# A change to a kernel

A Trainium2 kernel in raw Bass. Each change is traced through the code before it is run; then its result is given, and at the end why.

## The inputs

The reference program's inputs, by name, type and shape:

~~~text
x: float32 [8, 128, 128]
cond_1024: float32 [8, 128]
fside_Bx1x1024x16_0: float32 [8, 1, 128, 16]
L0_cond_router_W: float32 [256, 8]
L0_cond_router_bias: float32 [8]
L0_cond_w1: float32 [128, 256]
L0_cond_w3: float32 [128, 256]
L0_cond_w2: float32 [256, 128]
L0_cond_W1e: float32 [8, 128, 128]
L0_cond_W2e: float32 [8, 128, 128]
L0_ffn_router_w: float32 [8, 128]
L0_ffn_w1: float32 [128, 1536]
L0_ffn_w2: float32 [1536, 128]
L1_cond_W_z: float32 [128, 128]
L1_cond_U_z: float32 [128, 128]
L1_cond_C_z: float32 [128, 128]
L1_cond_b_z: float32 [128]
L1_cond_W_r: float32 [128, 128]
L1_cond_U_r: float32 [128, 128]
L1_cond_C_r: float32 [128, 128]
L1_cond_b_r: float32 [128]
L1_cond_W: float32 [128, 128]
L1_cond_U: float32 [128, 128]
L1_cond_C: float32 [128, 128]
L1_cond_b: float32 [128]
L1_ffn_W1: float32 [8, 128, 512]
L1_ffn_b1: float32 [8, 512]
L1_ffn_W2: float32 [8, 512, 128]
L1_ffn_b2: float32 [8, 128]
L1_ffn_gate_w: float32 [128, 8]
L1_ffn_gate_b: float32 [8]
L1_ffn_temperature: float32 []
L2_cond_W: float32 [128, 128]
L2_cond_fc_bias: float32 [128]
L2_ffn_gate_w: float32 [128, 8]
L2_ffn_gate_b: float32 [8]
L2_ffn_w1: float32 [8, 128, 512]
L2_ffn_b1: float32 [8, 512]
L2_ffn_w2: float32 [8, 512, 128]
L2_ffn_b2: float32 [8, 128]
L3_cond_Wx: float32 [128, 128]
L3_cond_Wh: float32 [128, 128]
L3_cond_b: float32 [128]
L3_ffn_P_w: float32 [64, 128]
L3_ffn_U1: float32 [12, 64]
L3_ffn_U2: float32 [12, 64]
L3_ffn_U3: float32 [12, 64]
L3_ffn_W1: float32 [12, 512, 128]
L3_ffn_W2: float32 [12, 128, 512]
L3_ffn_b2: float32 [12, 128]
~~~

## The kernel

This version passes the check below. Parts that the changes do not touch are left out, as marked.

~~~python
from contextlib import ExitStack
import concourse.bass as bass
from concourse import mybir
F32 = mybir.dt.float32
F32R = mybir.dt.float32r
ALU = mybir.AluOpType
ACT = mybir.ActivationFunctionType
AX = mybir.AxisListType
P = 128
B, T, D = 8, 128, 128
CT = 32
CHUNKS = T // CT
N = CT * B
TILES = N // P
E = 8
E3 = 12
NR3 = 3
F = 512
Q = F // P
R = 16
DA = 64
LU = E * Q // 2
RSQRT2 = 0.5 ** 0.5
TILE_M = 32
L0_EARLY = "C0 C1 C2 C3 F0 F1 F2 F3 F4 F5 C4 C5".split()
L0_LATE = "C0 C1 C2 C3 C4 C5 F0 F1 F2 F3 F4 F5".split()
L0_UNITS = [("C", i, 0) for i in range(6)]
for k in range(1, CHUNKS):
    for u in L0_LATE if k == CHUNKS - 1 else L0_EARLY:
        L0_UNITS += [(u[0], int(u[1]), k if u[0] == "C" else k - 1)]
L0_UNITS += [("F", i, CHUNKS - 1) for i in range(6)]
HOLD = 4
MID_SLOT = 7
PACE = 4, 8, 20, 24, 28
REST_C = 4
GRU_SLOT = L0_UNITS.index(("F", 5, 0)) + 5
def layer_units(stream, k, first=0, last=LU):
    return [(stream, i, k) for i in range(first, last)]
UNITS = L0_UNITS[:-HOLD] + layer_units("A", 0) + L0_UNITS[-HOLD:]
UNITS += layer_units("B", 0, 0, LU - HOLD)
for k in range(1, CHUNKS):
    UNITS += layer_units("A", k) + layer_units("B", k - 1, LU - HOLD)
    UNITS += layer_units("B", k, 0, LU - HOLD if k < CHUNKS - 1 else LU)
SLOTS = len(UNITS) + 2
AT = {u: n for n, u in enumerate(UNITS)}
A_START = AT["A", 0, 0]
C3 = AT["A", 0, CHUNKS - 1]
SIG_SLOT = [AT["C", 5, k] + 5 for k in range(CHUNKS)]
SIG_SLOT[2] = AT["C", 5, CHUNKS - 1] + 1
SIG_LATE = SIG_SLOT[1]
GELU_AGAIN = AT["F", 5, 1]
W1_SLOTS = [AT[stream, i, k] for k in (1, 2) for stream, i in zip("AAABBB", (7, 10, 13, 6, 7, 10))]
SETS = {0: 2, 4: 2, 8: 2, 12: 1, 14: 1}
# ... lines 54 to 59 stand in the diff
    return u[0] in "CF" and u[:2] != ("C", 0) or u[0] in "AB" and u[1] in SET_ENDS
DOWNS = [n for n, u in enumerate(UNITS) if fills_y(u)]
def filled_by(stream, i, k):
    return DOWNS.index(AT[stream, min(end for end in SET_ENDS if end >= i), k])
def gru_steps(n):
    if n >= A_START:
        return [n - A_START + CT] if n - A_START < (CHUNKS - 1) * CT else []
    return []
def beat(n, quarter):
    g = 4 * (n - GRU_SLOT) + quarter
    if not GRU_SLOT <= n < A_START or g // 3 >= CT or g % 3 == 2:
# ... lines 71 to 77 stand in the diff
W2_LATE = 6
B2_STEP = 12
L3_WIDE = 8
AHEAD = [C3 + CT - 3 + j for j in range(E3 // 2)]
def x_early(n):
    stream, i, k = unit(n)
    return [("logits0", k)] if (stream, i) == ("A", 0) else [("logits1", k)] if (stream, i) == ("B", 0) else []
def x_mid(n):
    names = [(name, unit(n - lag)[2]) for name, lag, place in (
        ("c", 4, ("C", 5)), ("f", 4, ("F", 5)), ("logits", 5, ("C", 5)), ("sum0", BIAS_LAG, ("A", 0)),
        ("sum1", BIAS_LAG, ("B", 0))) if unit(n - lag)[:2] == place]
    return names
def x_late(n):
    names = [("mid", m) for m in range(3) if n == MID_SLOT + m // 2]
    names += [("zp", unit(n - 3)[2])] if unit(n - 3)[:2] == ("A", LU - 1) else []
    names += [("mid", 3)] if n == MID_SLOT + 4 else []
    names += [("score", 0)] if n == L3_SCORE else []
    return names
X = []
for n in range(SLOTS):
    X += x_early(n) + x_mid(n) + x_late(n)
L3_UPS = [(e, q) for e in range(L3_WIDE) for q in range(Q)]
L3_UPS += [(e, 2 * half + h) for half in range(2) for h in range(2) for e in range(L3_WIDE, E3)]
L3_STEPS_FIRST = (1 + L3_UPS.index((E3 - 1, 1))) // 3
M_PRO, M_L3 = 2, 2
Y_L3 = 2 * E3 // 4
def down_groups(c):
    groups = [(i, e, 4) for i in range(TILES) for e in range(0, E3, 4)]
    return groups[:-1] + [(TILES - 1, E3 - 4, 2), (TILES - 1, E3 - 2, 2)] if c == CHUNKS - 1 else groups
def m_of(*name):
    return M_PRO + X.index(name)
U0_L3 = len(UNITS)
Y0_L3 = len(DOWNS)
M0_L3 = M_PRO + len(X)
def routed(l, k):
    return 2 * k + l + 1 + ((l, k) == (1, CHUNKS - 1))
def at(start, n):
    return slice(start, start + n)
def made_by_act(n):
    return sum(stream in "FAB" or stream == "C" and i > 1 for stream, i, c in UNITS[:n + 1])
class OwnOrder:
    def __init__(self, engine, sem):
        self.engine, self.sem, self.n = engine, sem, 0
    def __call__(self, instruction):
        instruction.then_inc(self.sem, 1)
        self.n += 1
        self.engine.wait_ge(self.sem, self.n)
def adaln_ffn_program(nc, a, out):
    with ExitStack() as ctx:
# ... lines 127 to 137 left out
        earlier = sb("earlier", [P, E3, E3])
# ... lines 139 to 144 left out
        rnn_w = sb("rnn_w", [P, 2, D])
# ... lines 146 to 161 left out
        product = sb("product", [P, 2 * N])
        h3 = sb("h3", [P, B + T * B])
        xT = h3[:, B:]
        x3 = sb("x3", [P, T * B])
        x_in = x3[:, :].rearrange("p (b d) -> p b d", b=B)
        x1 = sb("x1", [P, T * B])
# ... lines 168 to 249 left out
        comb_x = sb("comb_x", [P, T * B // P * E])
# ... lines 251 to 267 left out
        def mix_places(l, c):
            if (l, c) == (0, 0):
                places = (x3[:, 0:2 * N], 2), (x3[:, 2 * N:], 2), (l3_cmp_a[:, 0:3 * N], 3), (z1m, 1)
# ... lines 271 to 290 left out
        ZR = psum("ZR")
# ... lines 292 to 308 left out
        gru_zr, gru_gates, gru_rh = sem("gru_zr"), sem("gru_gates"), sem("gru_rh")
# ... lines 310 to 325 left out
        rnn_pre, rnn_h = sem("rnn_pre"), sem("rnn_h")
# ... lines 327 to 362 left out
        late_loads += [
# ... lines 364 to 366 left out
            (rnn_w[:, 0, :], a["L3_cond_Wx"]),
            (rnn_w[:, 1, :], a["L3_cond_Wh"]),
# ... lines 369 to 381 left out
        def _(sp):
            x_by_step = a["x"].rearrange("b t d -> t b d")
            sp.dma_start(x_in[0:CT, :, :], x_by_step[0:CT, :, :]).then_inc(ld_x[0], 16)
            sp.dma_start(x_in[CT:T, :, :], x_by_step[CT:T, :, :]).then_inc(ld_x[1], 16)
# ... lines 386 to 442 left out
            load_w2(0, AT["A", 7, CHUNKS - 1] + 1)
            for third in (1, 2):
                load_w2(third, AT["A", LU - 1, CHUNKS - 1] + 1 + 3 * (third - 1))
# ... lines 446 to 477 left out
        def _(pool):
# ... lines 479 to 512 left out
            g = T * B // P - TILES
# ... lines 514 to 532 left out
            def gru_keep_of(step):
# ... lines 534 to 536 left out
                pool.wait_ge(gru_gates, 2 * step + 2)
# ... lines 538 to 550 left out
            for step in range(T):
# ... lines 552 to 554 left out
            pool.wait_ge(y_full, DOWNS.index(AT["F", 5, CHUNKS - 1]) + 1)
# ... lines 556 to 567 left out
                pool.wait_ge(l3_hid_hi, 2 * c + half + 1)
                nc.gpsimd.tensor_tensor(out=hid3[1][:, half, :], in0=gated[:, half, :], in1=hid3[0][:, half, :],
                                        op=ALU.subtract).then_inc(l3_hid_all, 1)
            for j in POOL_FIRST:
                scaled_low(0, j)
            for c in range(CHUNKS - 1):
                for half in range(2):
                    hidden_low(c, half)
                for j in range(E3 // 2):
                    scaled_low(c + 1, j)
            for half in range(2):
                hidden_low(CHUNKS - 1, half)
        @block.scalar
        def _(sc):
            sc.dma_start(l0_w13[:, 0, :], a["L0_cond_w1"]).then_inc(ld_w13[0], 16)
            sc.dma_start(l0_w13[:, 1, :], a["L0_cond_w3"]).then_inc(ld_w13[1], 16)
            sc.wait_ge(ident_made, 1)
            nc.scalar.activation(table[:, :], ident[:, 0:1], ACT.Tanh)
            def load_small(loads):
                for dst, src in loads:
                    sc.dma_start(dst, src).then_inc(ld_small, 16)
            sc.wait_ge(zeros, 1)
            load_small(small_loads[:9])
            def sigmoid_c():
                sc.wait_ge(m_free, M_PRO)
                nc.scalar.activation(sig_a[:, 0:T * B // P * E], score[:, 0:T * B // P * E], ACT.Sigmoid).then_inc(l0_sig, 1)
            def mid_copies(n):
                if n == MID_SLOT + 1:
                    m = bank_of("mid", 0)
                    sc.wait_ge(m_full, m_of("mid", 0) + 1)
                    nc.scalar.activation(l2_uT[:, :], m[:, 0:P], ACT.Copy)
                    nc.scalar.activation(l2_wT[:, :], m[:, P:2 * P], ACT.Copy).then_inc(m_free, 1)
                if n == MID_SLOT + 2:
                    m = bank_of("mid", 2)
                    sc.wait_ge(m_full, m_of("mid", 2) + 1)
                    sc.wait_ge(m_free, m_of("mid", 1) + 1)
                    nc.scalar.activation(b1T[:, :], m[:, 0:2 * E * Q], ACT.Copy)
                    nc.scalar.activation(l3_uT[:, :], m[0:DA, 256:256 + NR3 * E3], ACT.Copy).then_inc(m_free, 1)
                if n == MID_SLOT + 5:
                    sc.wait_ge(m_full, m_of("mid", 3) + 1)
                    sc.wait_ge(m_free, m_of("mid", 3))
                    nc.scalar.activation(l3_sT[:, :], bank_of("mid", 3)[:, 0:NR3 * E3], ACT.Copy).then_inc(m_free, 1)
            def gru_gates_of(step):
                sc.wait_ge(gru_zr, 2 * step + 1)
                nc.scalar.activation(zr_s[:, 1, :], HH[:, at(step % CT * B, B)], ACT.Tanh, scale=0.5).then_inc(gru_gates, 1)
                sc.wait_ge(gru_zr, 2 * step + 2)
                nc.scalar.activation(zr_s[:, 0, :], ZR[:, at(step % CT * B, B)], ACT.Tanh, scale=0.5).then_inc(gru_gates, 1)
            def gru_cand_of(step):
                sc.wait_ge(gru_hh, step + 1)
# ... lines 617 to 623 stand in the diff
                if (stream, i) == ("C", 1) or not stream:
                    return
                sc.wait_ge(u_full, n + 1)
                if (stream, i) == ("C", 0):
                    nc.scalar.activation(act[:, :], U[n % 2][:, :], ACT.Tanh, scale=0.5).then_inc(e_full, 1)
                elif stream == "C":
                    nc.scalar.activation(gated[:, n % 4, :], U[n % 2][:, :], ACT.Gelu).then_inc(ga_full, 1)
                elif stream == "F":
                    nc.scalar.activation(relu[:, i % 2, :], U[n % 2][:, :], ACT.Relu).then_inc(relu_done, 1)
                else:
                    for h in range(2):
                        col = (stream == "B") * E * Q + 2 * i + h
                        last = nc.scalar.activation(gated[:, n % 4, h * N:(h + 1) * N], U[n % 2][:, h * N:(h + 1) * N],
                                                    ACT.Gelu, bias=b1T[:, col:col + 1])
                    last.then_inc(ga_full, 1)
            def square_l0(n):
                stream, i, k = unit(n)
                if stream == "F":
                    sc.wait_ge(relu_done, k * 6 + i + 1)
                    nc.scalar.activation(gated[:, n % 4, :], relu[:, i % 2, :], ACT.Square).then_inc(ga_full, 1)
            def sigmoid_l0(n):
                if n in SIG_SLOT:
                    sc.wait_ge(m_free, m_of("logits", SIG_SLOT.index(n)) + 1)
                    nc.scalar.activation(sig_a[:, 0:TILES * E], score[:, 0:TILES * E], ACT.Sigmoid).then_inc(l0_sig, 1)
            def table_of(func):
                nc.scalar.activation(table[:, :], ident[:, 0:1], func)
            def softmax_tanh(count, n, r=R12):
                sc.wait_ge(soft_gap, count)
                nc.scalar.activation(r[1][:, 0:n], r[5][:, 0:n], ACT.Tanh, scale=0.5).then_inc(soft_tanh, 1)
            def routing(n):
                for l, stream in enumerate("AB"):
                    if unit(n - 1)[:2] == (stream, 0):
                        softmax_tanh(routed(l, unit(n - 1)[2]), TILES * E)
                if n == L3_SCORE + 2:
                    softmax_tanh(2 * CHUNKS, TILES * NR3 * E3, R3)
            def l2_input(n):
                if unit(n - 4)[:2] == ("A", LU - 1):
                    k = unit(n - 4)[2]
                    sc.wait_ge(pre_full, k + 1)
                    nc.scalar.activation(l2_in[:, :], bank_of("zp", k)[:, 0:N], ACT.Gelu).then_inc(l2_gelu, 1)
            def scaled_first_high(j):
                sc.wait_ge(weighted_full, j + 1)
                sc.wait_ge(u_full, AT["B", 2 * j + 1, CHUNKS - 1] + 1)
                nc.scalar.activation(scaled[0][:, 2 * j:2 * j + 2, :].rearrange("p e n -> p (e n)"), l3_weighted[:, j % 2, :],
                                     ACT.Copy).then_inc(scaled_hi, 1)
            def l3_high(n):
                if n - 1 in AHEAD:
                    scaled_first_high(AHEAD.index(n - 1))
                if n in W1_SLOTS:
# ... lines 673 to 702 left out
                        load_small(small_loads[9:])
                    if quarter == 3 and n == 1:
                        sigmoid_c()
                    if quarter == 3 and n not in (SIG_LATE, SIG_SLOT[2]):
                        sigmoid_l0(n)
                    if quarter == 3 and n != SIG_LATE:
                        square_l0(n)
                    if quarter == 3 and n == A_START - 1:
                        table_of(ACT.Gelu)
            for n in range(A_START, SLOTS):
                steps, rnn = gru_steps(n), rnn_steps(n)
                for step in steps:
                    gru_gates_of(step)
                    gru_cand_of(step)
                for step in rnn[:1]:
                    rnn_step(step)
                l2_input(n)
                hidden(n)
                l3_high(n - 1)
                for step in rnn[1:]:
                    rnn_step(step)
                sigmoid_l0(n)
                routing(n)
                square_l0(n)
            for n in range(SLOTS, AHEAD[-1] + 3):
                if n - 2 in AHEAD:
                    scaled_first_high(AHEAD.index(n - 2))
            def idle(*_):
                pass
            def scaled_high(c, j):
                sc.wait_ge(weighted_full, c * (E3 // 2) + j + 1)
                nc.scalar.activation(scaled[0][:, 2 * j:2 * j + 2, :].rearrange("p e n -> p (e n)"), weighted[:, j % 2, :],
                                     ACT.Copy).then_inc(scaled_hi, 1)
            def l3(c, step, route_next):
                for half in range(2):
                    for s in range(L3_STEPS_FIRST, E3 * Q // 3) if half else range(L3_STEPS_FIRST):
                        step(s)
                        if s == 7 and route_next:
                            softmax_tanh(2 * CHUNKS + c + 2, TILES * NR3 * E3, R3)
                    sc.wait_ge(u_full, U0_L3 + c * 2 + half + 1)
                    sc.wait_ge(y_full, Y0_L3 + c * Y_L3)
                    nc.scalar.activation(gated[:, half, :], U[half][:, :], ACT.Gelu).then_inc(l3_hid, 1)
                    sc.wait_ge(l3_hid, 2 * c + half + 1)
                    nc.scalar.activation(hid3[0][:, half, :], gated[:, half, :], ACT.Copy).then_inc(l3_hid_hi, 1)
                n = 0
                for j in range(E3 // 2 + 1):
                    for q in range(4 if j < E3 // 2 else 0):
                        n += 1
                        if n % 3 != 0:
# ... lines 752 to 759 stand in the diff
            for b in range(P // CT // 2, P // CT):
                sc.dma_start(out[(TILES - 1) * (P // CT) + b, T - CT:T, :],
                             acc_a[b * CT:(b + 1) * CT, TILES - 1, :]).then_inc(out_last, 16)
        @block.vector
        def _(dve):
            own = OwnOrder(dve, dve_own)
            v = nc.vector
            def tt(out, in0, in1, op):
                return v.tensor_tensor(out=out, in0=in0, in1=in1, op=op)
            def ts(out, in0, s1, op0, s2=None, op1=None):
                if op1 is None:
                    return v.tensor_scalar(out, in0, s1, None, op0)
                return v.tensor_scalar(out, in0, s1, s2, op0, op1)
            def stt(out, in0, scalar, in1, op0, op1):
                return v.scalar_tensor_tensor(out=out, in0=in0, scalar=scalar, in1=in1, op0=op0, op1=op1)
            def grp(t, g, n):
                return t[:, 0:g * n].rearrange("p (g n) -> p g n", g=g)
            def over(t, g, n):
                return t[:, 0:g].unsqueeze(2).to_broadcast([P, g, n])
            def by_tile(bank):
                return bank[:, 0:TILES * D].rearrange("p (i d) -> p i d", i=TILES)
            def pairs(t, g, n):
                return t[:, 0:g * n * n].rearrange("p (g a b) -> p g a b", g=g, a=n)
            def not_less(scores, g, n, least):
                s = grp(scores, g, n)
                return tt(pairs(least, g, n), s.unsqueeze(2).to_broadcast([P, g, n, n]),
                          s.unsqueeze(3).to_broadcast([P, g, n, n]), ALU.is_ge)
            def rank_compare(scores, g, n, room, parts=range(3)):
                least, both = [pairs(t, g, n) for t in room]
                if 0 in parts:
                    own(not_less(scores, g, n, room[0]))
                if 1 in parts:
                    own(tt(least, least, earlier[:, 0:n, 0:n].unsqueeze(1).to_broadcast([P, g, n, n]), ALU.mult))
                if 2 in parts:
                    own(tt(both, least, least.rearrange("p g a b -> p g b a"), ALU.subtract))
            def rank_mask_top(g, n, room, r=R12, parts=range(2)):
                score, sig_a, sig_b, rank, mask, gap, top, den = r
                limit = limits[:, 0:E] if n == E else limits[:, E:]
                if 0 in parts:
                    own(v.tensor_reduce(out=grp(rank, g, n), in_=pairs(room[1], g, n), axis=AX.X, op=ALU.add))
                if 1 in parts:
                    own(tt(grp(mask, g, n), grp(rank, g, n), limit.unsqueeze(1).to_broadcast([P, g, n]), ALU.is_lt))
            def softmax_gaps(g, n, r=R12):
                score, sig_a, sig_b, rank, mask, gap, top, den = r
                own(v.tensor_reduce(out=top[:, 0:g], in_=grp(score, g, n), axis=AX.X, op=ALU.max))
                tt(grp(gap, g, n), grp(score, g, n), over(top, g, n), ALU.subtract).then_inc(soft_gap, 1)
            def softmax_terms(count, g, n, r=R12):
                m = g * n
                score, sig_a, sig_b, rank, mask, gap, top, den = r
                dve.wait_ge(soft_tanh, count)
                own(ts(sig_b[:, 0:m], sig_a[:, 0:m], -1.0, ALU.mult, 1.0, ALU.add))
# ... lines 811 to 827 left out
            def gru_reset(step):
                h = h_of(step - 1)
                dve.wait_ge(gru_gates, 2 * step + 1)
# ... lines 831 to 851 left out
            v.tensor_copy(xT[:, 0:N].rearrange("d (t b) -> d b t", b=B),
                          ZR[:, 0:N].rearrange("d (b t) -> d b t", b=B)).then_inc(x_first, 1)
            for i in range(2):
                dve.wait_ge(x_turned, i + 2)
                x_part(i, at(CT, T - CT)).then_inc(x_rest, 1)
# ... lines 857 to 868 left out
            v.tensor_copy(h3[:, 0:B], condT[:, :]).then_inc(set_up, 1)
            GX = T * B // P
# ... lines 871 to 1019 left out
            def weigh(n):
# ... lines 1021 to 1026 left out
                by_expert = [t[:, cols].rearrange("p (e i t) -> p e i t", i=TILES, t=P) for t in (product, Y[j % 2])]
                tt(by_expert[0], by_expert[1], mix_of(l, k, first, SET_EXPERTS[i]), ALU.mult).then_inc(y_free, 1)
                dve.wait_ge(y_free, j + 1)
            def add_weighed(n, part):
                stream, i, k = unit(n)
                l, x = int(stream == "B"), chunk_of(x1, k)
                ends = i == LU - 1
                ins = tt(chunk_of(x3, k) if ends and l else x, x, product[:, at(part * N, N)], ALU.add)
# ... lines 1035 to 1056 left out
            LAST_ADDS = [(LU - 1, 3, weigh), (LU - 1, 3, add_first)]
# ... lines 1058 to 1065 left out
            def layer_sums(n):
                stream, i, k = unit(n - 3)
                if (stream, i) == ("A", LU - 1):
# ... lines 1069 to 1071 left out
                if (stream, i) == ("A", LU - 1):
# ... lines 1073 to 1116 left out
            def l3_gather(c):
                dve.wait_ge(rnn_h, (c + 1) * CT)
                v.tensor_copy(l3_in.rearrange("p (b t) -> p b t", b=B),
                              h3[:, at(c * N + B, N)].rearrange("p (t b) -> p b t", b=B)).then_inc(l3_ready, 1)
            def l3_residual(c):
                dve.wait_ge(summed[1], c + 1)
                v.tensor_copy(x3_c.rearrange("p (b t) -> p b t", b=B),
                              x3[:, at(c * N, N)].rearrange("p (t b) -> p b t", b=B)).then_inc(l3_ready, 1)
# ... lines 1125 to 1234 left out
            def l3(c, route_next):
                m0, y0 = M0_L3 + c * M_L3, Y0_L3 + c * Y_L3
                own(v.tensor_copy(mix2[:, :, :], comb[:, :].rearrange("p (i r e) -> p i r e", i=TILES, r=NR3)[:, :, 1, :]))
                if route_next and c:
                    l3_gather(c + 1)
                if route_next:
                    l3_scores(m0, M[1])
                    l3_compare()
                    l3_mask()
                    softmax_terms(2 * CHUNKS + 2 + c, GR, E3, R3)
                    softmax_combine(GR, E3, comb, R3)
                for e in range(W2_LATE, E3 if c == 0 else 0):
                    w2_low(e)
                sums = m0 + 1 if route_next else m0
                dve.wait_ge(m_full, sums + 1)
                if c:
                    dve.wait_ge(out_done, c * (B * 16))
                v.tensor_copy(acc_a[:, :, :], by_tile(M[0])).then_inc(m_free, 1)
                dve.wait_ge(m_free, sums + 1)
                if route_next:
                    l3_residual(c + 1)
                    l3_weights(c + 1)
                for j, (i, e0, count) in enumerate(down_groups(c)):
                    dve.wait_ge(y_full, y0 + j + 1)
                    for e4 in range(count):
                        e = e0 + e4
                        ins = stt(acc_a[:, i, :], Y[j % 2][:, e4 * D:(e4 + 1) * D], mix2[:, i, e:e + 1], acc_a[:, i, :],
                                  ALU.mult, ALU.add)
                        if e4 < count - 1:
                            own(ins)
                        else:
                            ins.then_inc(y_free, 1)
                            dve.wait_ge(y_free, y0 + j + 1)
                    late = int(c == CHUNKS - 2)
                    if route_next and j >= late:
                        l3_scale(c + 1, j - late)
                if c == CHUNKS - 2:
                    l3_scale(c + 1, E3 // 2 - 1)
            for c in range(CHUNKS):
                l3(c, c < CHUNKS - 1)
        @block.tensor
        def _(pe):
            def mm(out, lhsT, rhs, start=True, stop=True, shared=False):
# ... lines 1278 to 1284 left out
            def tmm(out, lhsT, rhs, start=True, stop=True, shared=False):
                cols = lhsT.shape[-1]
                if width == whole:
                    return mm(out, lhsT, rhs, start, stop, shared)
                for col in range(0, cols, width):
                    part = at(col, min(width, cols - col))
                    last = mm(out[part, :], lhsT[:, part], rhs, start, stop, shared)
# ... lines 1292 to 1296 left out
            def mm3(out, lhsT, rhs, first, last, shared=False):
                mm(out, lhsT[0], rhs[0], first, False, shared)
                mm(out, lhsT[1], rhs[0], False, False, shared)
                return mm(out, lhsT[0], rhs[1], False, last, shared)
# ... lines 1301 to 1308 left out
            def keep_busy(products):
                for _ in range(products):
                    mm(HH[:, 0:P], ident[:, :], ident[:, :])
# ... lines 1312 to 1314 left out
            for b in range(B):
                last = nc.tensor.transpose(ZR[:, at(b * CT, CT)], x_in[0:CT, b, :], ident[0:CT, 0:CT])
            last.then_inc(x_turned, 1)
            keep_busy(4)
            def turn_rest():
                pe.wait_ge(ld_x[1], 16)
                for i in range(2):
                    for b in range(4):
                        last = nc.tensor.transpose(Y[i][:, b * T:(b + 1) * T], x_in[:, 4 * i + b, :], ident[:, :])
                    last.then_inc(x_turned, 1)
            def router_c():
                pe.wait_ge(ld_first, 16 * FIRST)
                pe.wait_ge(consts, 4)
                tmm(M[0][:, 0:B], cond[:, :], ident[0:B, 0:B])
                tmm(M[0][:, B:B + 3 * E + 1], ones_row[:, 0:P], rows[:, :])
                tmm(M[0][:, 64:64 + E], l0f_rw_in[:, :], ident[0:E, 0:E]).then_inc(m_full, 1)
                pe.wait_ge(x_rest, 2)
                rows_again = [l0_rw[:, half, :].unsqueeze(1).to_broadcast([P, P // E, E]) for half in range(2)]
                for i in range(T * B // P):
                    tmm(M[1][:, at(i * E, P)], xT[:, i * P:(i + 1) * P], rows_again[0])
                pe.wait_ge(set_up, 1)
                last = tmm(M[1][:, at(T * B // P * E, P)], cond_tok[:, :], rows_again[1])
                last.then_inc(m_full, 1)
            def bank(*name):
                wait_m(m_of(*name))
                return bank_of(*name)
            def later_set_up():
                pe.wait_ge(ld_small, 16 * SMALL)
                m = bank("mid", 0)
                turn(m[:, 0:P], l2_v[:, :])
                turn(m[:, P:2 * P], l2_w_in[:, :]).then_inc(m_full, 1)
                m = bank("mid", 1)
                pe.wait_ge(set_up, 2)
                tmm(m[0:40, 0:3 * D], cond_tok[:, 0:40], gru_c[:, :]).then_inc(m_full, 1)
            def address_set_up():
                m = bank("mid", 2)
                tmm(m[:, 0:2 * E * Q], b1_in[:, :], ident[0:2 * E * Q, 0:2 * E * Q])
                tmm(m[0:DA, 256:256 + NR3 * E3], l3_u_in[:, :], ident[0:NR3 * E3, 0:NR3 * E3]).then_inc(m_full, 1)
            def score_set_up():
                pe.wait_ge(m_free, m_of("mid", 2) + 1)
                m = bank("mid", 3)
                tmm(m[:, 0:NR3 * E3], l3_p_in[:, :], l3_uT[:, :]).then_inc(m_full, 1)
            def gru_inputs(chunk):
                for g, bank in ((0, ZR[:, 0:N]), (1, HH[:, 0:N]), (2, HH[:, N:2 * N])):
                    tmm(bank, pair_w[:, g * D:(g + 1) * D].bitcast(F32), sel_pair[:, :].bitcast(F32), g != 2, False, True)
                    tmm(bank, gru_w[:, g, :], x1[:, at(chunk * N, N)], False, False, True)
            def gru_gates_of(step):
                if step == 0:
                    pe.wait_ge(gru_scaled, 1)
                else:
                    pe.wait_ge(gru_h, step)
                if step == 0:
                    pe.wait_ge(pair_ready, 1)
                if step % CT == 0:
                    pe.wait_ge(m_free, m_of("f", step // CT) + 1)
# ... lines 1370 to 1388 stand in the diff
                    pe.wait_ge(silu_done, k + 1)
                elif (stream, i) == ("C", 1):
                    pe.wait_ge(gd_full, k + 1)
                else:
                    pe.wait_ge(ga_full, made_by_act(n))
            def project(n, halves=(0, 1)):
                stream, i, k = unit(n)
                if not stream:
                    return
                if 0 in halves:
                    project_waits(n)
                for h in halves:
                    u = U[n % 2][:, h * N:(h + 1) * N]
                    if stream in "AB":
                        cols = at((2 * i + h) % Q * P, P)
                        last = tmm(u, up[stream == "B"][:, i // 2, cols], (l1_x, l2_x)[stream == "B"][:, :])
                    elif stream == "F":
                        last = tmm(u, l0f_up[:, at((2 * i + h) * P, P)], c0[k % 2][:, :])
                    else:
                        w = l0_w13[:, i, h * P:(h + 1) * P] if i < 2 else l0_up[:, 2 * (i - 2) + h, :]
                        last = tmm(u, w, xT[:, k * N:(k + 1) * N])
                if 1 in halves:
                    last.then_inc(u_full, 1)
            def project_waits(n):
                stream, i, k = unit(n)
                if n in (0, 1):
                    pe.wait_ge(ld_w13[n], 16)
                if n == 0:
                    pe.wait_ge(x_first, 1)
                if n == 2:
                    pe.wait_ge(ld_l0, 16 * L0_LOADS)
                if (stream, i, k) == ("F", 0, 0):
                    pe.wait_ge(ld_l0f, 16 * L0F_LOADS)
                if (stream, i) == ("F", 0):
                    pe.wait_ge(m_free, m_of("c", k) + 1)
                if (stream, i) == ("A", 0):
                    pe.wait_ge(l1_split, 2 * (k + 1))
                if (stream, i) == ("B", 0):
                    pe.wait_ge(m_free, m_of("zp", k) + 1)
                if stream in "AB" and (i, k) == (0, 0):
                    pe.wait_ge(ld_up[stream == "B"], 16 * (E // 2))
                if n >= 2:
                    wait_hidden(n - 2)
            def down_layer(n):
                stream, i, k = unit(n)
                j = filled_by(stream, i, k)
                cols = at(i // 2 % 2 * N if i < 12 else 0, N)
                pe.wait_ge(ga_full, made_by_act(n))
                if i in SETS:
# ... lines 1438 to 1520 left out
            def l2_pre(n):
                if unit(n - 4)[:2] == ("A", LU - 1):
# ... lines 1523 to 1525 left out
            def l2_inner(n):
                if unit(n - 3)[:2] == ("A", LU - 1):
                    k = unit(n - 3)[2]
                    m, x = bank("zp", k), x1[:, at(k * N, N)]
                    tmm(m[:, 0:N], pair_w[:, 3 * D:].bitcast(F32), sel_pair[:, :].bitcast(F32), True, False, True)
                    pe.wait_ge(summed[0], k + 1)
                    tmm(m[:, 0:N], l2_wT[:, :], x, False, False, True)
                    tmm(m[:, N:], l2_v[:, :], x, False, True, True).then_inc(m_full, 1)
            def idle(*_):
                pass
            def l3_scores(c, idx, bank, product):
                pe.wait_ge(l3_ready, 2 * c + 1)
                wait_m(idx)
                for i in range(TILES):
                    last = product(bank[:, i * NR3 * E3:(i + 1) * NR3 * E3], l3_in[:, i * P:(i + 1) * P], l3_sT[:, :])
                last.then_inc(m_full, 1)
            def l3_first(n):
                if n == L3_SCORE:
                    l3_scores(0, m_of("score", 0), bank_of("score", 0), tmm)
            for n in range(A_START):
                if n == GRU_SLOT:
                    use_columns(tiled)
                for quarter in range(4):
                    gates, cand_step = beat(n, quarter)
                    if gates is not None:
                        gru_gates_of(gates)
                    if cand_step is not None:
                        gru_cand_of(cand_step)
                    if quarter < 2:
                        project(n, (quarter,))
                    else:
                        if quarter == 2:
                            sums_l0(n)
                        down(n - 2, (quarter - 2,))
                if n == 0:
                    turn_rest()
                if n == 1:
                    router_c()
                if n == MID_SLOT:
                    later_set_up()
                if n == MID_SLOT + 1:
                    address_set_up()
                if n == MID_SLOT + 4:
                    score_set_up()
            for n in range(A_START, SLOTS):
                rnn = rnn_steps(n)
                for step in gru_steps(n):
                    gru_gates_of(step)
                logits(n)
                project(n)
# ... lines 1576 to 1581 stand in the diff
                sums_l0(n)
                layer_bias(n)
                l2_pre(n)
                down(n - 2)
                for step in rnn[1:]:
                    rnn_step(step, tmm)
                l2_inner(n)
                l3_first(n)
            def l3(c, step, route_next):
                m0, y0 = M0_L3 + c * M_L3, Y0_L3 + c * Y_L3
                for n, (e, q) in enumerate(L3_UPS, 1):
                    if e % 2 == q == 0:
                        if c:
                            pe.wait_ge(scaled_all, (c - 1) * (E3 // 2) + len(POOL_FIRST) + e // 2 + 1)
                        else:
                            pe.wait_ge(*low_of(e // 2))
                    last = mm3(U[q // 2][:, q % 2 * N:(q % 2 + 1) * N], [w[:, e, q * P:(q + 1) * P] for w in l3_up],
                               [x[:, e, :] for x in scaled], e == q % 2 == 0, e == E3 - 1, True)
                    if q % 2 == 1 and e == E3 - 1:
                        last.then_inc(u_full, 1)
                    if n % 3 == 0:
                        step(n // 3 - 1)
                    if n == 8 and route_next:
                        l3_scores(c + 1, m0, M[1], mm)
                pe.wait_ge(l3_ready, 2 * c + 2)
                wait_m(m0 + 1 if route_next else m0)
                pe.wait_ge(third_ready, c + 1)
                for i in range(TILES):
                    mm(M[0][:, i * D:(i + 1) * D], dwT_third[:, i * P:(i + 1) * P], l3_b2[:, :], True, False)
                    last = mm(M[0][:, i * D:(i + 1) * D], x3_c[:, i * P:(i + 1) * P], ident[:, :], False, True)
                last.then_inc(m_full, 1)
                n = 0
                for j, (i, e0, count) in enumerate(down_groups(c)):
                    pe.wait_ge(y_free, y0 + j - 1)
                    if c == i == 0:
                        pe.wait_ge(w2_split, e0 + count)
                    for q in range(2 * Q):
                        hid, w = (hid3[0], (0, 1)) if q < Q else (hid3[1], (0,))
                        if j == 0 and q % 2 == 0:
                            pe.wait_ge(l3_hid_hi if q < Q else l3_hid_all, 2 * c + q % Q // 2 + 1)
                        b = q % Q
                        hid = hid[:, b // 2, (b % 2) * N + i * P:(b % 2) * N + (i + 1) * P]
                        for side in w:
                            last = mm(Y[j % 2][:, 0:count * D].rearrange("p (e d) -> p e d", e=count), hid,
                                      l3_dn[side][:, at(e0, count), b, :], q == side == 0, q == 2 * Q - 1)
                        if q == 2 * Q - 1:
                            last.then_inc(y_full, 1)
                        if q % 2 == 1:
                            n += 1
# ... lines 1631 to 1639 stand in the diff
        "L0_cond_w2", "L0_cond_W1e", "L0_cond_W2e", "L0_ffn_router_w", "L0_ffn_w1", "L0_ffn_w2", "L1_cond_W_z",
        "L1_cond_U_z", "L1_cond_C_z", "L1_cond_b_z", "L1_cond_W_r", "L1_cond_U_r", "L1_cond_C_r", "L1_cond_b_r",
        "L1_cond_W", "L1_cond_U", "L1_cond_C", "L1_cond_b", "L1_ffn_W1", "L1_ffn_b1", "L1_ffn_W2", "L1_ffn_b2",
        "L1_ffn_gate_w", "L1_ffn_gate_b", "L1_ffn_temperature", "L2_cond_W", "L2_cond_fc_bias", "L2_ffn_gate_w",
        "L2_ffn_gate_b", "L2_ffn_w1", "L2_ffn_b1", "L2_ffn_w2", "L2_ffn_b2", "L3_cond_Wx", "L3_cond_Wh", "L3_cond_b",
        "L3_ffn_P_w", "L3_ffn_U1", "L3_ffn_U2", "L3_ffn_U3", "L3_ffn_W1", "L3_ffn_W2", "L3_ffn_b2"]
def kernel(**inputs):
    import numpy as np
    import concourse.bacc as bacc
    from concourse.bass_utils import run_bass_kernel_spmd
    nc = bacc.Bacc("TRN2", target_bir_lowering=False, num_devices=1, dynamic_dma_scratch_size=1024)
    arrays, aps = {}, {}
    for name in _INS:
        arr = np.atleast_1d(np.ascontiguousarray(inputs[name]))
        arrays[name + "_dram"] = arr
        aps[name] = nc.dram_tensor(name + "_dram", arr.shape, F32, kind="ExternalInput").ap()
    out = nc.dram_tensor("out_dram", (B, T, D), F32, kind="ExternalOutput").ap()
    adaln_ffn_program(nc, aps, out)
    result = run_bass_kernel_spmd(nc, [arrays], core_ids=[0])
    return result.results[0]["out_dram"]
~~~

## The check

Each version is built for the chip and then run in the instruction-level simulator with its race detector on. The run must end, and the outputs must be finite and agree with the reference within bounds. A version can fail by a data race, a semaphore race, a deadlock, NaN or inf, wrong values, a read of memory that it has not written, or a refusal by the build. The simulator fills memory that was never written with NaN and refuses most reads of bytes that still belong to an earlier tile.

## Change 1, to the kernel above

~~~diff
--- before.py
+++ after.py
@@ -54,6 +54,7 @@
 SET_ENDS = [i + 2 * experts - 1 for i, experts in SETS.items()]
 SET_EXPERTS = {i + 2 * experts - 1: experts for i, experts in SETS.items()}
 BIAS_LAG = 7
+RNN_AGAIN = AT["B", LU - 1, CHUNKS - 2] + 4
 def unit(n):
     return UNITS[n] if 0 <= n < len(UNITS) else ("", 0, 0)
 def fills_y(u):
@@ -71,7 +72,16 @@
         return None, None
     return (g // 3, None) if g % 3 == 0 else (None, g // 3)
 def rnn_steps(n):
-    return [2 * (n - C3), 2 * (n - C3) + 1] if C3 <= n < C3 + CT else []
+    if C3 - CT <= n < C3:
+        return [n - (C3 - CT)]
+    if C3 <= n < C3 + CT // 2:
+        return [CT + 2 * (n - C3), CT + 2 * (n - C3) + 1]
+    if RNN_AGAIN <= n < len(UNITS):
+        return [2 * (CT + n - RNN_AGAIN), 2 * (CT + n - RNN_AGAIN) + 1]
+    return []
+def rnn_place(step):
+    return at((N if step // CT % 2 == 0 else 0) + step % CT * B, B)
+RNN_L3 = 2 * (CT + len(UNITS) - RNN_AGAIN)
 L3_SCORE, L3_DW = [C3 + CT // 2 + i for i in (0, 8)]
 W2_SLOTS = [C3 + CT // 2 + i for i in (-4, -3, -2, -1, 6, 7, 8, 9, 10, 11, 12, 13)]
 POOL_FIRST = [0, 1, 2, 4]
@@ -617,7 +627,7 @@
                 nc.scalar.activation(cand, HH[:, at(N + step % CT * B, B)], ACT.Tanh).then_inc(gru_cand, 1)
             def rnn_step(step):
                 sc.wait_ge(rnn_pre, step + 1)
-                nc.scalar.activation(h3[:, at((step + 1) * B, B)], ZR[:, at(step % CT * B, B)], ACT.Tanh,
+                nc.scalar.activation(h3[:, at((step + 1) * B, B)], ZR[:, rnn_place(step)], ACT.Tanh,
                                      bias=rnn_b[:, 0:1]).then_inc(rnn_h, 1)
             def hidden(n):
                 stream, i, k = unit(n)
@@ -752,8 +762,11 @@
                             step(16 + n - n // 3 - 1)
                     if route_next and j:
                         scaled_high(c + 1, j - 1)
+            def rnn_rest(step):
+                if step < T:
+                    rnn_step(step)
             for c in range(2):
-                l3(c, lambda s, c=c: rnn_step((c + 2) * CT + s), True)
+                l3(c, lambda s, c=c: rnn_rest(RNN_L3 + c * CT + s), True)
             l3(2, idle, True)
             l3(CHUNKS - 1, idle, False)
             sc.wait_ge(y_free, Y0_L3 + CHUNKS * Y_L3 + 1)
@@ -1370,19 +1383,26 @@
                     gru_inputs(step // CT)
                 h = h_states[:, at((step - 1) % CT * B, B)]
                 for g in (1, 0):
+                    if g == 0 and step > T - CT:
+                        pe.wait_ge(rnn_h, step - (T - CT))
                     tmm((ZR, HH)[g][:, at(step % CT * B, B)], gru_u[:, g, :], h, False, False, True).then_inc(gru_zr, 1)
             def gru_cand_of(step):
                 pe.wait_ge(gru_rh, step + 1)
                 tmm(HH[:, at(N + step % CT * B, B)], gru_u[:, 2, :], rh[:, :], False, False, True).then_inc(gru_hh, 1)
             def rnn_inputs(c, product):
-                if c:
-                    pe.wait_ge(rnn_h, c * CT)
+                if c == 1:
+                    pe.wait_ge(rnn_h, CT)
+                    pe.wait_ge(gru_gates, 2 * T)
+                if c == 2:
+                    pe.wait_ge(rnn_h, 2 * CT)
+                if c == 3:
+                    pe.wait_ge(rnn_h, 3 * CT)
                 pe.wait_ge(summed[1], c + 1)
-                product(ZR[:, 0:N], rnn_w[:, 0, :], x3[:, at(c * N, N)], True, False, True)
+                product(ZR[:, at(N if c % 2 == 0 else 0, N)], rnn_w[:, 0, :], x3[:, at(c * N, N)], c % 2 == 1, False, True)
             def rnn_step(step, product):
                 if step:
                     pe.wait_ge(rnn_h, step)
-                product(ZR[:, at(step % CT * B, B)], rnn_w[:, 1, :], h3[:, at(step * B, B)], False, False, True).then_inc(rnn_pre, 1)
+                product(ZR[:, rnn_place(step)], rnn_w[:, 1, :], h3[:, at(step * B, B)], False, False, True).then_inc(rnn_pre, 1)
             def wait_hidden(n):
                 stream, i, k = unit(n)
                 if (stream, i) == ("C", 0):
@@ -1576,6 +1596,8 @@
                 for step in gru_steps(n):
                     gru_cand_of(step)
                 for step in rnn[:1]:
+                    if step < CT:
+                        pe.wait_ge(gru_gates, 2 * (T - CT + step) + 2)
                     if step % CT == 0:
                         rnn_inputs(step // CT, tmm)
                     rnn_step(step, tmm)
@@ -1631,9 +1653,13 @@
                             if n % 3 != 0:
                                 step(16 + n - n // 3 - 1)
             pe.wait_ge(w1_split, E3)
+            def rnn_rest(step):
+                if step < T:
+                    if step == T - CT:
+                        rnn_inputs(CHUNKS - 1, mm)
+                    rnn_step(step, mm)
             for c in range(2):
-                rnn_inputs(c + 2, mm)
-                l3(c, lambda s, c=c: rnn_step((c + 2) * CT + s, mm), True)
+                l3(c, lambda s, c=c: rnn_rest(RNN_L3 + c * CT + s), True)
             l3(2, idle, True)
             l3(CHUNKS - 1, idle, False)
 _INS = ["x", "cond_1024", "fside_Bx1x1024x16_0", "L0_cond_router_W", "L0_cond_router_bias", "L0_cond_w1", "L0_cond_w3",
~~~

### Trace

1. The hunks in order.
- Constants: adds `RNN_AGAIN`.
- `rnn_steps`: new slots for the RNN. Adds `rnn_place` (which half of `ZR`) and `RNN_L3`.
- ACT `rnn_step`: reads `ZR[:, rnn_place(step)]`.
- ACT L3: steps run from `RNN_L3 + c * CT + s`, guarded by `step < T`.
- PE `gru_gates_of`: new wait on `rnn_h` before the `ZR` product. `rnn_inputs`: new waits, half of `ZR` and start flag by parity. `rnn_step`: new place.
- PE slot loop: new wait on `gru_gates` before RNN steps under 32.
- PE L3: `rnn_inputs(3)` moves inside `rnn_rest`, and the call before each `l3` goes.

2. Slot numbers. `L0_UNITS` has 48 entries. A0 is 44..59, the held F units are 60..63, B0 starts at 64..75, and A1 is 76..91. The rest of B0 is 92..95 and B1 is 96..107. A2 is 108..123, the rest of B1 is 124..127, and B2 is 128..139. A3 is 140..155, the rest of B2 is 156..159, and B3 is 160..175. So `A_START`=44, `C3`=140, `len(UNITS)`=176, `SLOTS`=178 and `RNN_AGAIN`=163.

3. Step coverage. n=108..139 gives steps 0..31. n=140..155 gives 32..63 in pairs. n=163..175 gives 64..89. `RNN_L3` = 2*(32+13) = 90. L3 offers s=0..15 in the ups (48 entries, every third) and 16..31 in the downs (24 counts, 16 not divisible by 3). So c=0 gives 90..121, and c=1 gives 122..127 with the rest skipped. All 128 steps run once and in order on both engines. ACT's split is at `L3_STEPS_FIRST` = 40//3 = 13 and counts the same s.

4. GRU beside RNN. `gru_steps(n)` gives n-12, so 96..127 at n=108..139. RNN step s shares a slot with GRU step 96+s. Both now use bank `ZR`: GRU in columns 0..255, RNN chunk 0 in 256..511.

5. Do the written-bits survive the sharing? At n=108 `gru_gates_of(96)` comes first on PE and calls `gru_inputs(3)`, whose `ZR` product has start true (`g != 2`). The Trainium skill's PSUM page says such a matmul clears bits over the whole 2 KiB bank on the quadrants it writes. `tmm` in column pieces writes all four quadrants over 128 columns. So bits of 256..511 are clear when `rnn_inputs(0)` runs with start false (`c % 2 == 1` is false): it overwrites and sets them, and `rnn_step` adds. No later start hits `ZR` until n=140, because `gru_inputs` runs only at `step % CT == 0`.

6. Chunk 1: start true into 0..255 clears the whole bank. Live values in 256..511 are finished by `pe.wait_ge(rnn_h, CT)`, and the GRU values by `pe.wait_ge(gru_gates, 2 * T)`. Chunk 2: start false into 256..511, whose bits chunk 1 cleared and nothing set since; it overwrites. Chunk 3: start true into 0..255 after `rnn_h` 96, which means every chunk 2 value has been read. `rnn_place` gives N for even chunks and 0 for odd ones, matching `rnn_inputs`. Steps 90..95 use `mm` on values begun by `tmm`; both cover all 128 partitions and accumulate on the same bits.

7. Can PE write `ZR` while ACT reads it? The PSUM page calls for guarding by bank and quadrant, so disjoint halves do not help. Trip s=0: PE writes HH, then `ZR` (`gru_zr` 193, 194). ACT reads them and raises `gru_gates` to 193, 194. PE waits `gru_gates` >= 2*96+2 = 194 before `rnn_inputs(0)` and `rnn_step(0)`. ACT reads the upper half on `rnn_pre` 1 and raises `rnn_h` to 1. At n=109, step 97 > 96, so before g=0 PE waits `rnn_h` >= 1. Middle, s=15: `gru_gates` >= 224, then `rnn_h` >= 16 at GRU step 112. Last, s=31: `gru_gates` >= 256, then the n=140 waits. GRU step 96 needs no RNN wait, as no RNN read precedes it. Each crossing has its wait.

8. Within the RNN alone, step s writes after `rnn_h` >= s, so ACT's previous read is done. `rnn_inputs(2)` waits 64 and `rnn_inputs(3)` waits 96. Closed.

9. Do the waits form a cycle in 108..139? PE per slot: gates, logits, project, cand, `gru_gates` wait, RNN, down. ACT per slot: gates, cand, RNN, `l2_input`, hidden. ACT's gates need only PE's gates. ACT's cand needs PE's cand, which needs `gru_rh`; of the two gates, `gru_reset` waits only on the r gate. PE's RNN wait needs ACT's gates, already passed. ACT's RNN needs PE's RNN. PE's next g=0 needs ACT's RNN of the previous slot. PE's project needs hidden of n-2. No cycle.

10. `rnn_inputs` inputs. Chunk 0 at 108 waits `summed[1]` >= 1; B0 ends at 95, so that sum is near 98. Chunk 1 at 140: B1 ends at 127. Chunk 2 at 163 is the tight one: B2 ends at 159, its `down` is in PE slot 161, and `LAST_ADDS` places weigh and first add at lag 3, slot 162. PE has issued everything through 162 and `project(163)` before waiting, so that work is available to DVE. The exact increment line is left out, but the order of slots gives it its inputs.

11. Chunk 3 now waits `summed[1]` >= 4 at s=6 of `l3(0)`, which is PE n=21, before all of L3 chunk 0 is issued. The sum needs `down(175)`, done in PE slot 177, and DVE places it before its `l3(0)`. Could DVE need PE beyond n=21 first? `l3_scores(1)` is at n=8, and the other L3 products serve DVE's `l3`, which follows. ACT's matching step waits `rnn_pre` and DVE's sums need no later ACT work that is printed. Closed on the printed lines.

12. Gather waits. `l3_gather(0)` needs `rnn_h` 32, reached at n=139, before `L3_SCORE`=156. Chunk 1's 64 is met at n=155. `l3_gather(2)` in DVE `l3(1)` needs 96, raised at s=5 of `l3(0)`. `l3_gather(3)` in `l3(2)` needs 128, raised at s=5 of `l3(1)`. All are earlier than before.

13. `h3` aliases `xT`. Step s writes `xT[:, s*B:]` from slot 108. Printed `xT` readers are `router_c` at slot 1 and C projections, the last at slot 35. Initial state `h3[:, 0:B]` is copied in set-up. Whether an omitted scratch place reuses `h3` between 108 and 139 is not printed.

14. `rnn_w` and `rnn_b` are first read at 108 instead of 140. `rnn_w` comes by `late_loads`; the wait that covers it is in left-out lines, since `rnn_inputs` has none. It cannot be judged here and stays the remaining risk.

15. Semaphores. `gru_gates`, `rnn_h` and `rnn_pre` have one incrementing engine each, in program order, and PE's new waits are monotone: 194..256 on `gru_gates`. No second incrementer or clear appears. Operands are the same kinds as before; the new column range ends at 512, exactly one bank.

16. Weighing. The riskiest new access is RNN chunk 0 in the bank that GRU chunk 3 is using. `pe.wait_ge(gru_gates, 2 * (T - CT + step) + 2)` closes one direction, and `pe.wait_ge(rnn_h, step - (T - CT))` the other. The clear in `gru_inputs(3)` makes start false right. No fault follows from the printed lines; the unseen load wait for `rnn_w` is the chief doubt. The forecast is that it passes.

Verdict before the run: it passes the check (chance of passing: 80 in 100).

### Result

The version passed the check. It also gave the right result on a Trainium2 chip.

## Why change 1 passed

A near version failed with a data race:

~~~text
PsumBankConflict: PSUM bank conflict (core 0): PE WRITE(ZR) and the earlier Activation READ(ZR) both use PSUM bank 6, partitions 0-31, and nothing orders them: the earlier instruction is Activation instruction #520 and engine PE is only synchronized with Activation instructions through #519.
Prior Instruction I-2196 : ACT Activation wait:S[gru_zr]>=194 out=[dt.float32@zr_s_set:[[16, 128], [1, 8]]] in=[dt.float32@ZR_set:[[512, 128], [1, 8]], 0, 0.5, 0] func=ActivationFunctionType.Tanh  update:S[gru_gates]++1
[cut]
~~~

From that version to this one (the hunks that bear on the fault; 4 others are left out):

~~~diff
--- before.py
+++ after.py
@@ -1375,4 +1384,6 @@
                 h = h_states[:, at((step - 1) % CT * B, B)]
                 for g in (1, 0):
+                    if g == 0 and step > T - CT:
+                        pe.wait_ge(rnn_h, step - (T - CT))
                     tmm((ZR, HH)[g][:, at(step % CT * B, B)], gru_u[:, g, :], h, False, False, True).then_inc(gru_zr, 1)
             def gru_cand_of(step):
@@ -1586,4 +1597,6 @@
                     gru_cand_of(step)
                 for step in rnn[:1]:
+                    if step < CT:
+                        pe.wait_ge(gru_gates, 2 * (T - CT + step) + 2)
                     if step % CT == 0:
                         rnn_inputs(step // CT, tmm)
~~~

The riskiest place is slot n=108. There GRU step 96 and RNN step 0 share bank `ZR`, in columns 0..255 and 256..511. Disjoint columns do not help. The Trainium skill's PSUM page says that two engines on one bank and quadrant collide whatever the address, and the message applies the same rule.

The near version's message names ACT's `Tanh` with `wait:S[gru_zr]>=194`, the z gate of step 96, whose update takes `gru_gates` to 194. PE was ordered only through #519. That is likely the r gate, seen through `gru_reset` and the `gru_rh` wait. PE's conflicting write is not printed; it is likely the first piece of `rnn_inputs(0)`.

The new line `pe.wait_ge(gru_gates, 2 * (T - CT + step) + 2)` asks for 194 at step 0 and 256 at step 31, before PE's RNN writes. The reverse direction, ACT reading RNN step s while PE writes the next z gate, is closed by `pe.wait_ge(rnn_h, step - (T - CT))`. No run of a version lacking only that wait is shown.

The written-bits also hold. `gru_inputs(3)` starts with a clear of the bank, so chunk 0 begins with start false. Chunk 1's clear follows `rnn_h` 32 and `gru_gates` 256, and chunk 3's follows `rnn_h` 96.

The trace in hindsight. The forecast was right. Step 7 decided it: it found the bank crossing and both waits, with the same `gru_zr` 194 that the message prints. Steps 5 and 6 closed the written-bits.

Recounted: `RNN_AGAIN` 163, `RNN_L3` 90, steps 90..121 and 122..127 in L3, chunk 3's inputs at s=6 (PE n=21), `gru_gates` 194, 224 and 256.

Steps 10, 11, 13 and 14 rested partly on left-out lines. So did step 9's claim about `gru_reset`, whose body is cut. The pass settles for this check the doubts on `rnn_w` loading, reuse of `h3`, and a deadlock through `summed[1]`. The right result on the chip is a separate run that agrees.

To carry over. When a change moves a recurrence into the free half of a PSUM bank that another recurrence still uses, check for waits in both directions between each PE write and each ScalarE read of that bank, and check which start flag clears whose written-bits.
